# A change to a kernel

A Trainium2 kernel in raw Bass. Each change is traced through the code before it is run; then its result is given, and at the end why.

## The inputs

The reference program's inputs, by name, type and shape:

~~~text
x: float32 [8, 512, 320]
ctx_2048: float32 [8, 1601, 512]
fside_Bx4x4_0: float32 [8, 4, 4]
L0_xattn_w_q: float32 [320, 320]
L0_xattn_w_k: float32 [512, 320]
L0_xattn_w_v: float32 [512, 320]
L0_xattn_w_k_ip: float32 [512, 320]
L0_xattn_w_v_ip: float32 [512, 320]
L0_xattn_w_out: float32 [320, 320]
L0_xattn_b_out: float32 [320]
~~~

## The kernel

This version passes the check below. Parts that the changes do not touch are left out, as marked.

~~~python
import numpy as np
import concourse.bass as bass
from concourse import mybir
from contextlib import ExitStack
FP32 = mybir.dt.float32
F32R = mybir.dt.float32r
ALU = mybir.AluOpType
ACT = mybir.ActivationFunctionType
AX = mybir.AxisListType
B, S, D, C = 8, 512, 320, 512
HEADS, DH = 20, 16
TOKENS = 1601
IPT = 8
TEXT = TOKENS - IPT
KEYS = 1600
GH = 4
NG = HEADS // GH
GR = GH * DH
CT = C // 128
QT = S // 128
FULL = KEYS // 128
TAIL = KEYS - FULL * 128
TAILV = TEXT - FULL * 128
KT = FULL + 1
HALF = KEYS // 2
CHUNK = HALF // 2
QHALF = S // 2
VW = DH + 1
PARTS = 2
STACK = 3 * DH
ROWS = STACK + PARTS
SIDES = 2
SIDE = 128 // SIDES
HEADS_IN_TURN = (2, 0, 3, 1)
RING = 3
EXPS = FULL * GH + GH // 2
BLOCKS = (0, 0, 1)
Q_BLOCKS = (0, 1, 0)
LOADS = SIDES * (len(BLOCKS) + len(Q_BLOCKS))
TAIL_LOADS = SIDES * len(BLOCKS)
BANKS = 3
VISITS = FULL * GH // BANKS + 1
ROUNDS = VISITS
LEAD = 3
CHUNKS = FULL // 4
WIDE = 512
PAIRS = GH // SIDES * QT
NEGS = SIDES * PARTS * PAIRS
PROB_RING = 3
V_RING = 18
SCALE = float(DH) ** -0.5
NEG = -10000.0
GRID_W, GRID_H = 32, 16
V_EARLY = 9
V_FIRST = 11
PV_AT = {0: FULL, 2: 0, 3: 1, 4: 2, 6: 3, 7: 4, 8: 5, 10: 6, 11: 7, 12: 8, 14: 9, 15: 10, 16: 11}
NEG_AT = 14
BLOCK = 32
TURNED = HEADS * IPT // BLOCK
IP_LOADS = 128 // BLOCK * TURNED
def work_plan(first, last):
    plan = {}
    def put(g, piece, total, *turns):
        at = 0
        for v, count in turns:
            assert (g, v) not in plan
            plan[g, v] = (piece, (at, at + count, total))
            at += count
        assert at == total
# ... lines 70 to 89 left out
    put(2, ("WA",), 1, (2, 1))
    put(2, ("WB",), 1, (3, 1))
    if last:
        for t in range(QT):
            put(4, ("OUT_EARLY", t), 4, (8 + 2 * t, 2), (9 + 2 * t, 2))
    if not last:
        put(2, ("V", 0), 4, (4, 1), (5, 3))
        put(2, ("K", 5, 0), 4, (6, 1), (7, 1), (8, 2))
        put(2, ("V", 1), 4, (9, 3), (10, 1))
        put(2, ("K", 5, 1), 4, (11, 1), (12, 1), (13, 2))
        put(2, ("V", 2), 4, (15, 2), (16, 2))
        put(3, ("Q", 5), 3, (0, 3))
        put(3, ("V", 3), 4, (1, 3), (2, 1))
        put(3, ("K", 6, 0), 4, (3, 1), (4, 1), (5, 2))
# ... lines 104 to 114 left out
    return plan
def begins(turn):
    return turn is not None and turn[0] == 0
def ends(turn):
    return turn is not None and turn[1] == turn[2]
SPLITS = tuple((("Q", g + 2), ("K", g + 3, 0), ("K", g + 3, 1)) for g in range(NG))
TURN_AT = (12, 13, 14, 15)
INVERT_AT = 4
SOFTMAX_AT = (3, 5, 6, 9, 10, 11)
def work_order(first, last):
    plan, order = work_plan(first, last), {}
    for g in range(NG):
        for v in range(VISITS):
            if v == NEG_AT and not (last and g == NG - 1):
                order["NEG", g + 1] = len(order)
            piece, turn = plan.get((g, v), (None, None))
            if begins(turn):
                order[piece] = len(order)
    return order
ALL = (0, 4, 4)
HALVES = ((0, 2, 4), (2, 4, 4))
PRO_PLAN = [(p, ALL, 0) for p in (("K", 0, 0), ("K", 1, 0), ("K", 0, 1))] + [(("Q", 0), (0, 3, 3), 0), (("K", 1, 1), ALL, 0)]
PRO_PLAN += [(p, ALL, 0) for p in (("V", 0), ("V", 1), ("KIP",), ("V", 2), ("IP", 0))] + [(("Q", 1), (0, 3, 3), 0)]
TWO_PLACES = len(PRO_PLAN)
# ... lines 139 to 143 left out
PRO_ROUNDS = [(0, r) for r in range(1, ROUNDS)] + [(0, 0)] + [(1, r) for r in range(LEAD)]
SECOND_HALF = SIDES * CHUNKS * QT // BANKS + 1
PRO = [piece for piece, turn, _ in PRO_PLAN if begins(turn)]
PRO_ORDER = {p: n for n, p in enumerate(PRO)}
FIRST_WORK = len(work_order(True, False))
LOOP_WORK = len(work_order(False, False))
def tiles_at(v):
    return range(v * BANKS, min(EXPS, (v + 1) * BANKS))
def round_at(group_no, v):
    r = v + LEAD
    n = group_no + 1 + r // ROUNDS
    return (n, r % ROUNDS) if n < B * NG else (None, None)
def v_slot(b, t):
    return (b * FULL + t) % V_RING if t < FULL else V_RING
def side_of(head):
    return head // 2, head % 2
def cross_attention(nc, x, x_t, ctx_t, ctx_ip_t, boxes, grid, own_k_rows, own_v_rows, ident, w_q, w_k, w_v, w_k_ip, w_v_ip,
                    w_out, b_out, out):
    scratch_k = nc.dram_tensor("scratch_k", (RING, PARTS, GR, KEYS), FP32, kind="Internal").ap()
    scratch_q = nc.dram_tensor("scratch_q", (RING, PARTS, GR, S), FP32, kind="Internal").ap()
    scratch_r = nc.dram_tensor("scratch_r", (GH, S), FP32, kind="Internal").ap()
    ctx = ExitStack()
    with ctx:
        def sb(name, shape, dt=FP32):
            return ctx.enter_context(nc.sbuf_tensor(name, shape, dt))
        def sem(name):
            return ctx.enter_context(nc.semaphore(name))
        wq = sb("wq", [128, 3, D])
        wk = sb("wk", [128, CT, D])
        wv = sb("wv", [128, CT, D])
# ... lines 174 to 179 left out
        box = sb("box", [128, B, 4, 4])
        inside = sb("inside", [128, B, QT, 4])
        cmp = sb("cmp", [128, B, QT, 4])
        outside = sb("outside", [128, B, QT])
        mask = sb("mask", [128, B, QT, IPT])
        ctxt = sb("ctxt", [128, CT, KEYS])
        xt = sb("xt", [128, 3, S])
        xres = sb("xres", [128, QT, D])
        k_full = sb("k_full", [128, 2, CHUNK])
        k_parts = sb("k_parts", [128, PARTS, HALF])
        q_full = sb("q_full", [128, QHALF])
        q_parts = sb("q_parts", [128, PARTS, QHALF])
        k_stack = sb("k_stack", [128, RING, GH // SIDES, KEYS])
        k_tail = sb("k_tail", [128, RING, GH // SIDES, SIDES * TAIL])
        q_stack = sb("q_stack", [128, RING, GH // SIDES, S])
        v_ones = sb("v_ones", [128, V_RING + 1, HEADS * VW])
        probs = sb("probs", [128, PROB_RING, GH, S])
        probs_tail = sb("probs_tail", [128, GH // 2, S])
        tile_max = sb("tile_max", [128, PAIRS, CHUNKS + 1, SIDES])
        neg_max = sb("neg_max", [128, SIDES, PAIRS])
        neg_parts = sb("neg_parts", [128, NEGS])
        neg_rows = sb("neg_rows", [NEGS, 128])
        zero = sb("zero", [128, 1])
        o_sum = sb("o_sum", [128, S])
# ... lines 204 to 206 left out
        o_t = sb("o_t", [128, 4, S])
        kip = sb("kip", [128, NG, B * IPT])
        vip = sb("vip", [128, 3, B * IPT])
        kip_own = sb("kip_own", [128, NG, 8, IPT])
        vip_own = sb("vip_own", [128, 3, 8, IPT])
        s_ip = sb("s_ip", [128, QT, HEADS * IPT])
        p_ip = sb("p_ip", [128, QT, HEADS * IPT])
        ip_max = sb("ip_max", [128, QT, HEADS])
        ip_sum = sb("ip_sum", [128, QT, HEADS])
        p_turned = s_ip[:, :, :].rearrange("p q n -> p (q n)").rearrange("p (j t n) -> p j t n", j=TURNED, t=QT)
        early = probs[:, :, :, :].rearrange("p a h n -> p (a h n)")
        wk_ip = early[:, 0:CT * D].rearrange("p (c n) -> p c n", c=CT)
        wv_ip = early[:, CT * D:2 * CT * D].rearrange("p (c n) -> p c n", c=CT)
        ctx_ip = early[:, 2 * CT * D:2 * CT * D + CT * B * IPT].rearrange("p (c n) -> p c n", c=CT)
        exp_bank = ctx.enter_context(nc.psum_tensor("exp_bank", [128, BANKS, 512], FP32))
        max_bank = ctx.enter_context(nc.psum_tensor("max_bank", [128, BANKS, 512], FP32))
        pv_bank = ctx.enter_context(nc.psum_tensor("pv_bank", [128, 512], FP32))
        work_bank = ctx.enter_context(nc.psum_tensor("work_bank", [128, 512], FP32))
# ... lines 225 to 234 left out
        spread_inverted = sem("spread_inverted")
        consts_loaded = sem("consts_loaded")
        ctx_loaded = sem("ctx_loaded")
        x_loaded = sem("x_loaded")
        ctx_next_loaded = sem("ctx_next_loaded")
        x_next_loaded = sem("x_next_loaded")
        residual_loaded = sem("residual_loaded")
        cleared = sem("cleared")
        mask_step = sem("mask_step")
        stack_cleared = sem("stack_cleared")
        stack_end_cleared = sem("stack_end_cleared")
        k_copied = sem("k_copied")
        k_high = sem("k_high")
# ... lines 248 to 255 left out
        pv_done = sem("pv_done")
# ... lines 257 to 261 left out
        ip_turned = sem("ip_turned")
# ... lines 263 to 276 left out
        work_empty = sem("work_empty")
        out_stored = sem("out_stored")
        def work_number(b, piece, first, last):
            local = work_order(first, last)[piece]
            if first:
                return len(PRO) + local
            return b * LOOP_WORK + (len(PRO) + FIRST_WORK - LOOP_WORK + local)
        def round_place(n, r):
            return exp_bank if n == 0 and r % 2 else max_bank
        def exp_place(n, at):
            if n < B * NG - 1:
                return exp_bank[:, at % BANKS, :]
            return (max_bank if at // BANKS % 2 else exp_bank)[:, at % BANKS, :]
        def exp_turn(n, v):
            if n < B * NG - 1:
                return list(tiles_at(v))
            return [] if v % 2 else [at for u in (v, v + 1) if u < VISITS for at in tiles_at(u)]
        def piece_place(number):
            return exp_bank[:, BANKS - 1, :] if number < TWO_PLACES and number % 2 else work_bank[:, :]
        def out_place(t):
            return max_bank[:, t, 0:D] if t < BANKS else exp_bank[:, 0, 0:D]
        def batches(body):
            for b in range(B):
                body(b, b == 0, b == B - 1)
        def exact(ap):
            return ap.bitcast(F32R)
        def loads_of(n):
            return ((n // RING + 1) * LOADS - (0 if n % RING else LOADS - SIDES * len(BLOCKS))) * 16
        block = ctx.enter_context(nc.Block())
        @block.sync
        def _(sp):
            def store_k(n):
                sp.wait_ge(k_split, n * 2 + 2)
                for half in range(2):
                    sp.dma_start(scratch_k[n % RING, :, :, half * HALF:(half + 1) * HALF].rearrange("a r n -> r a n"),
                                 k_parts[half * GR:(half + 1) * GR, :, :]).then_inc(k_stored, 16)
            def store_q(n):
                sp.wait_ge(q_step, n * 2 + 2)
                for half in range(2):
                    sp.dma_start(scratch_q[n % RING, :, :, half * QHALF:(half + 1) * QHALF].rearrange("a r n -> r a n"),
                                 q_parts[half * GR:(half + 1) * GR, :, :]).then_inc(q_stored, 16)
            def slot_free(n):
                if n >= RING:
                    sp.wait_ge(scores_ready, (n - RING + 1) * EXPS)
            def k_side(n, side):
                return scratch_k[n % RING].rearrange("a (i s c) n -> s a i c n", s=SIDES, c=GH // SIDES)[side]
            def load_k(n):
                sp.wait_ge(k_stored, (n + 1) * 32)
                slot = n % RING
                for side in range(SIDES):
                    for block, part in enumerate(BLOCKS):
                        row = side * SIDE + block * DH
                        sp.dma_start(k_stack[row:row + DH, slot, :, :], k_side(n, side)[part]).then_inc(stack_loaded[slot], 16)
            def load_tail(n):
                slot = n % RING
                for side in range(SIDES):
                    for block, part in enumerate(BLOCKS):
                        row = side * SIDE + block * DH
                        sp.dma_start(k_tail[row:row + DH, slot, :, side * TAIL:(side + 1) * TAIL],
                                     k_side(n, side)[part][:, :, FULL * 128:KEYS]).then_inc(tail_loaded[slot], 16)
            def load_first_k(c):
                sp.wait_ge(k_stored, 32)
                for side in range(SIDES):
                    for block, part in enumerate(BLOCKS):
                        row = side * SIDE + block * DH
                        sp.dma_start(k_stack[row:row + DH, 0, c, :], k_side(0, side)[part][:, c, :])\
                          .then_inc(stack_loaded[0] if c else head_loaded, 16)
            def load_q(n, loaded):
                sp.wait_ge(q_stored, (n + 1) * 32)
                slot = n % RING
                for side in range(SIDES):
                    src = scratch_q[slot].rearrange("a (i s c) n -> s a i c n", s=SIDES, c=GH // SIDES)[side]
                    row = side * SIDE
                    for block, part in enumerate(Q_BLOCKS):
                        sp.dma_start(q_stack[row + block * DH:row + (block + 1) * DH, slot, :, :], src[part])\
                          .then_inc(loaded, 16)
            def load_x(b):
                sp.dma_start(xt[:, 0:2, :], x_t[b, 0:256, :].rearrange("(c p) n -> p c n", p=128)).then_inc(x_loaded, 16)
                sp.dma_start(xt[0:64, 2, :], x_t[b, 256:D, :]).then_inc(x_loaded, 16)
            def pack(group_no, g, out_done):
                sp.wait_ge(o_scaled, group_no + 1)
                if out_done is not None:
                    sp.wait_ge(work_full, out_done + 1)
                for h in range(GH):
                    row = (g % 2) * GR + h * DH
                    sp.dma_start(o_t[row:row + DH, g // 2, :], o_sum[h * 32:h * 32 + DH, :]).then_inc(o_packed, 16)
            def pack_ip(b):
                sp.wait_ge(ip_turned, (b + 1) * QT)
                for a in range(128 // BLOCK):
                    rows = slice(a * BLOCK, (a + 1) * BLOCK)
                    for j in range(TURNED - 1):
                        sp.dma_start(o_t[j * BLOCK:(j + 1) * BLOCK, 3, a * 128:(a + 1) * 128],
                                     p_turned[rows, j, :, :].rearrange("p t n -> p (t n)")).then_inc(ip_packed, 16)
                    sp.dma_start(o_t[64:96, 2, :].rearrange("p (t a n) -> p a t n", t=QT, n=BLOCK)[:, a, :, :],
                                 p_turned[rows, TURNED - 1, :, :]).then_inc(ip_packed, 16)
            def store_out(b, t, number):
                sp.wait_ge(work_empty, number + 1)
                sp.dma_start(out[b, t * 128:(t + 1) * 128, :], xres[:, t, :]).then_inc(out_stored, 16)
            def load_ctx_half(c):
                chunk = lambda a: a.rearrange("p (f c n) -> p f c n", f=2, c=2)[:, :, c, :]
                for ct in range(CT):
                    sp.dma_start(chunk(ctxt[:, ct, :]), chunk(ctx_t[0, ct * 128:(ct + 1) * 128, :]))\
                      .then_inc(ctx_loaded if c else start_loaded[ct], 16)
# ... lines 380 to 441 left out
        def _(pe):
            def strips(rows):
                return [(at, min(32, rows - at)) for at in range(0, rows, 32)]
            def k_piece(g, c, ct_range, place=work_bank):
                for ct in ct_range:
                    if g == 0 and c == 0:
                        pe.wait_ge(start_loaded[ct], 32)
                    for half in range(2):
                        keys = half * HALF + c * CHUNK
                        for at, rows in strips(GR):
                            dims = (g % NG) * GR + at
                            last = nc.tensor.matmul(place[half * GR + at:half * GR + at + rows, 0:CHUNK],
                                                    wk[:, ct, dims:dims + rows], ctxt[:, ct, keys:keys + CHUNK],
                                                    start=(ct == 0), stop=(ct == CT - 1))
                if ct_range[-1] == CT - 1:
                    last.then_inc(work_full, 1)
            def q_piece(g, ct_range, place=work_bank):
                for ct in ct_range:
                    for half in range(2):
                        for at, rows in strips(GR):
                            dims = (g % NG) * GR + at
                            last = nc.tensor.matmul(place[half * GR + at:half * GR + at + rows, 0:QHALF],
                                                    wq[:, ct, dims:dims + rows], xt[:, ct, half * QHALF:(half + 1) * QHALF],
                                                    start=(ct == 0), stop=(ct == 2))
                if ct_range[-1] == 2:
                    last.then_inc(work_full, 1)
            def ip_piece(g, q_number, kip_count, place=work_bank):
                pe.wait_ge(work_empty, q_number + 1)
                pe.wait_ge(kip_ready, kip_count)
                for n in range(2):
                    for at, rows in strips(128):
                        last = nc.tensor.matmul(place[at:at + rows, n * 64:(n + 1) * 64],
                                                q_full[:, n * 128 + at:n * 128 + at + rows],
                                                kip_own[:, g % NG, :, :].rearrange("p h t -> p (h t)"), start=True, stop=True)
                last.then_inc(work_full, 1)
            def v_piece(t, ct_range, place=work_bank):
                for ct in ct_range:
                    if t < FULL:
                        for at, rows in strips(128):
                            key = t * 128 + at
                            last = nc.tensor.matmul(place[at:at + rows, 0:D], ctxt[:, ct, key:key + rows], wv[:, ct, :],
                                                    start=(ct == 0), stop=(ct == CT - 1))
                    else:
                        for side in range(SIDES):
                            for at, rows in strips(TAILV):
                                key, row = FULL * 128 + at, side * TAIL + at
                                last = nc.tensor.matmul(place[row:row + rows, 0:D // SIDES].rearrange("p (g n) -> p g n", g=NG),
                                                        ctxt[:, ct, key:key + rows],
                                                        wv[:, ct, :].rearrange("p (g s n) -> p s g n", g=NG, s=SIDES)[:, side, :, :],
                                                        start=(ct == 0), stop=(ct == CT - 1))
                if ct_range[-1] == CT - 1:
                    last.then_inc(work_full, 1)
            def ip_or_heads(k, t, at, rows):
                first = at // BLOCK * 128 + t * BLOCK if k == 3 else t * 128 + at
                return slice(first, first + rows)
            def out_piece(t, k_range, bank=work_bank[:, 0:D], k_end=3):
                for k in k_range:
                    deep = (128, 128, 97, 128)[k]
                    for at, rows in strips(128):
                        last = nc.tensor.matmul(bank[at:at + rows, :], o_t[0:deep, k, ip_or_heads(k, t, at, rows)],
                                                wout[0:deep, k, :], start=(k == 0), stop=(k == k_end))
                if k_range[-1] == k_end:
                    last.then_inc(work_full, 1)
            def out_early(t, turn):
                for n in range(turn[0], turn[1]):
                    k = (3, 2, 0, 1)[n]
                    deep = slice(64, 97) if k == 2 else slice(0, 128)
                    for at, rows in strips(128):
                        last = nc.tensor.matmul(work_bank[at:at + rows, 0:D], o_t[deep, k, ip_or_heads(k, t, at, rows)],
                                                wout[deep, k, :], start=(n == 0), stop=(n == 3))
                if turn[1] == 4:
                    last.then_inc(work_full, 1)
            def out_end(t, bank):
                for at, rows in strips(128):
                    last = nc.tensor.matmul(bank[at:at + rows, :], o_sum[:, t * 128 + at:t * 128 + at + rows], wout_end[:, :],
                                            start=True, stop=True)
                last.then_inc(work_full, 1)
            def spread_sums():
                for h in range(GH):
                    row = h * 32 + DH
                    last = nc.tensor.matmul(work_bank[h * 32:(h + 1) * 32, :], ident_f[:, row:row + 1].to_broadcast([128, 32]),
                                            o_sum[:, :], start=True, stop=True)
                last.then_inc(spread_done, 1)
            def negative_piece(group_no):
                pe.wait_ge(neg_step, group_no * 3 + 3)
                nc.tensor.matmul(work_bank[0:NEGS, 0:128], neg_parts[:, :], ident_f[:, :], start=True, stop=True)\
                  .then_inc(work_full, 1)
            def work(b, piece, turn, first, last):
                number = lambda p: work_number(b, p, first, last)
                kind = piece[0]
                if begins(turn):
                    pe.wait_ge(work_empty, number(piece))
                if kind == "K":
                    k_piece(piece[1], piece[2], range(turn[0], turn[1]))
                elif kind == "Q":
                    if piece[1] == 5 and begins(turn):
                        pe.wait_ge(x_next_loaded, (b + 1) * 32)
                    q_piece(piece[1], range(turn[0], turn[1]))
                elif kind == "IP":
                    ip_piece(piece[1], number(("Q", piece[1])), b + (2 if piece[1] >= NG else 1))
                elif kind == "V":
                    if piece[1] == 0 and begins(turn):
                        pe.wait_ge(ctx_next_loaded, (b + 1) * CT * 16)
                    v_piece(piece[1], range(turn[0], turn[1]))
                elif kind == "OUT":
                    if piece[1] == 0 and begins(turn):
                        pe.wait_ge(o_packed, b * NG * 64)
                        pe.wait_ge(ip_packed, b * IP_LOADS * 16)
                    out_piece(piece[1], range(turn[0], turn[1]))
                elif kind == "OUT_EARLY":
# ... lines 552 to 569 left out
            def begin_round(n, r):
                if n == 0 and r == 1:
                    pe.wait_ge(head_loaded, LOADS * 16)
                if r == (0 if n else SECOND_HALF):
                    pe.wait_ge(stack_loaded[n % RING], loads_of(n))
                if n == 0:
                    taken = r - 2 if r else ROUNDS - 1
                else:
                    taken = n * ROUNDS + r
                if taken > 0:
                    pe.wait_ge(max_taken, taken)
            def begin_third(n, r):
                taken = n * (ROUNDS - 1) + r - 1 if n else r - 2
                if taken > 0:
                    pe.wait_ge(max_third_taken, taken)
            def max_tile(n, r, k):
                i, slot = (r - 1) * BANKS + k, n % RING
                side, at, chunk = i % SIDES, i // (SIDES * CHUNKS), i // SIDES % CHUNKS
                c, t = at // QT, at % QT
                stack = slice(side * SIDE, side * SIDE + STACK)
                nc.tensor.matmul(round_place(n, r)[:, k, :], exact(q_stack[stack, slot, c, t * 128:(t + 1) * 128]),
                                 exact(k_stack[stack, slot, c, chunk * WIDE:(chunk + 1) * WIDE]),
                                 start=True, stop=True).then_inc(max_scores, 1)
            def max_rest(n):
                slot = n % RING
                for at in range(PAIRS):
                    c, t = at // QT, at % QT
                    for side in range(SIDES):
                        stack = slice(side * SIDE, side * SIDE + STACK)
                        mm = nc.tensor.matmul(max_bank[:, side, at * TAIL:(at + 1) * TAIL],
                                              exact(q_stack[stack, slot, c, t * 128:(t + 1) * 128]),
                                              exact(k_stack[stack, slot, c, CHUNKS * WIDE:KEYS]), start=True, stop=True)
                        if at == PAIRS - 1:
                            mm.then_inc(max_scores, 1)
            def max_round(n, r):
                begin_round(n, r)
                if r == 0:
                    max_rest(n)
                else:
                    for k in range(BANKS - 1):
                        max_tile(n, r, k)
            def max_third(n, r):
                begin_third(n, r)
                max_tile(n, r, BANKS - 1)
            def exp_tile(n, at):
                slot, bank = n % RING, exp_place(n, at)
                if at == FULL * GH:
                    pe.wait_ge(tail_loaded[slot], (n // RING + 1) * TAIL_LOADS * 16)
                if n < B * NG - 1 or at < BANKS:
                    before = n * EXPS + at - (BANKS if at >= 2 else 2)
                else:
                    before = n * EXPS + at - 2 * BANKS
                if before >= 0:
                    pe.wait_ge(probs_ready, before + 1)
                if n == B * NG - 1 and at == BANKS:
                    pe.wait_ge(max_taken, B * NG * ROUNDS)
                    pe.wait_ge(max_third_taken, B * NG * (ROUNDS - 1))
                if at < FULL * GH:
                    kt, j = at // GH, at % GH
                    side, c = side_of(HEADS_IN_TURN[j])
                    stack = slice(side * SIDE, side * SIDE + ROWS)
                    nc.tensor.matmul(bank[:, :], exact(k_stack[stack, slot, c, kt * 128:(kt + 1) * 128]),
                                     exact(q_stack[stack, slot, c, :]), start=True, stop=True).then_inc(scores_ready, 1)
                else:
                    j = at - FULL * GH
                    nc.tensor.matmul(bank[:, :], exact(k_tail[0:SIDE + ROWS, slot, j, :]),
                                     exact(q_stack[0:SIDE + ROWS, slot, j, :]), start=True, stop=True).then_inc(scores_ready, 1)
            def pv_tile(group_no, kt):
                b, g = group_no // NG, group_no % NG
                pe.wait_ge(probs_ready, group_no * EXPS + min(EXPS, (kt + 1) * GH))
                if kt == 0:
                    pe.wait_ge(o_read, group_no)
                for h in range(GH):
                    head = g * GH + h
                    p = probs[:, kt % PROB_RING, h, :] if kt < FULL else probs_tail[:, side_of(h)[1], :]
                    last = nc.tensor.matmul(pv_bank[h * 32:h * 32 + VW, :],
                                            v_ones[:, v_slot(b, kt), head * VW:(head + 1) * VW], p,
                                            start=(kt == 0), stop=(kt == FULL))
                last.then_inc(pv_done, 1)
            def ip_keys(place):
                for g in range(NG):
                    for half in range(2):
                        for ct in range(CT):
                            last = nc.tensor.matmul(place[half * GR:(half + 1) * GR, g * 64:(g + 1) * 64],
                                                    wk_ip[:, ct, g * GR:(g + 1) * GR], ctx_ip[:, ct, :],
                                                    start=(ct == 0), stop=(ct == CT - 1))
                last.then_inc(work_full, 1)
            def ip_values(place):
                for m, rows in enumerate((128, 128, 64)):
                    for ct in range(CT):
                        last = nc.tensor.matmul(place[0:rows, m * 64:(m + 1) * 64],
                                                wv_ip[:, ct, m * 128:m * 128 + rows], ctx_ip[:, ct, :],
                                                start=(ct == 0), stop=(ct == CT - 1))
                last.then_inc(work_full, 1)
            rounds = iter(PRO_ROUNDS)
            for piece, turn, beside in PRO_PLAN:
# ... lines 666 to 670 left out
                if piece[0] == "K":
                    if piece == ("K", 0, 1):
                        pe.wait_ge(ctx_loaded, CT * 16)
                    k_piece(piece[1], piece[2], range(turn[0], turn[1]), place)
                elif piece[0] == "Q":
# ... lines 676 to 743 left out
        def _(act):
            def copy(dst, src):
                return nc.scalar.activation(dst, src, ACT.Copy)
            def k_copy(n, c, number, place=work_bank):
                act.wait_ge(work_full, number + 1)
                if n:
                    act.wait_ge(k_split, (n - 1) * 2 + c + 1)
                copy(k_full[:, c, :], place[:, 0:CHUNK]).then_inc(work_empty, 1)
            def q_copy(n, number, place=work_bank):
                act.wait_ge(work_full, number + 1)
                if n:
                    act.wait_ge(q_step, n * 2)
                copy(q_full[:, :], place[:, 0:QHALF]).then_inc(work_empty, 1)
            def v_copy(b, t, number, place=work_bank):
                act.wait_ge(work_full, number + 1)
                before = b * FULL + t - V_RING if t < FULL else (b - 1) * FULL + FULL - 1
                if before >= 0:
                    old_b, old_t = (before // FULL, before % FULL) if t < FULL else (b - 1, FULL)
                    act.wait_ge(pv_done, (old_b * NG + NG - 1) * KT + old_t + 1)
                v = v_ones[:, v_slot(b, t), :].rearrange("p (h d) -> p h d", d=VW)
                if t < FULL:
# ... lines 765 to 773 left out
            def negative_copy(group_no, number, first_group):
                act.wait_ge(work_full, number + 1)
                if not first_group:
                    act.wait_ge(neg_loaded, group_no * 32)
                rows = NEGS
                copy(neg_rows[:, :], work_bank[0:rows, 0:128]).then_inc(work_empty, 1)
                act.wait_ge(work_empty, number + 1)
                for side in range(SIDES):
                    first_row = side * SIDE + STACK
                    act.dma_start(q_stack[first_row:first_row + PARTS, group_no % RING, :, :],
                                  neg_rows[side * (rows // SIDES):(side + 1) * (rows // SIDES), :]).then_inc(neg_loaded, 16)
            def exp_tile(group_no, at):
                act.wait_ge(scores_ready, group_no * EXPS + at + 1)
                kt, j = at // GH, at % GH
                if j == 0:
                    if kt == FULL:
                        done = group_no * KT
                    elif kt >= PROB_RING:
                        done = group_no * KT + kt - PROB_RING + 1
                    else:
                        done = (group_no - 1) * KT + kt + FULL - PROB_RING + 1
                    if done > 0:
                        act.wait_ge(pv_done, done)
                dst = probs[:, kt % PROB_RING, HEADS_IN_TURN[j], :] if kt < FULL else probs_tail[:, j, :]
                nc.scalar.activation(dst, exp_place(group_no, at), ACT.Exp, scale=SCALE).then_inc(probs_ready, 1)
            def o_copy(group_no):
                act.wait_ge(pv_done, (group_no + 1) * KT)
                act.wait_ge(o_packed, group_no * 64)
                copy(o_sum[:, :], pv_bank[:, :]).then_inc(o_read, 1)
            for ct in range(CT):
                act.dma_start(wk[:, ct, :], w_k[ct * 128:(ct + 1) * 128, :]).then_inc(start_loaded[ct], 16)
            for piece in PRO:
                number = PRO_ORDER[piece]
# ... lines 807 to 811 left out
                elif piece[0] == "KIP":
                    act.wait_ge(work_full, number + 1)
                    copy(kip[:, :, :].rearrange("p g n -> p (g n)"), place[:, 0:D]).then_inc(work_empty, 1)
                elif piece[0] == "VIP":
                    act.wait_ge(work_full, number + 1)
                    copy(vip[:, 0:2, :].rearrange("p m n -> p (m n)"), place[:, 0:128])
                    copy(vip[0:64, 2, :], place[0:64, 128:192]).then_inc(work_empty, 1)
                elif piece[0] == "IP":
                    act.wait_ge(work_full, number + 1)
                    src = place[:, 0:128].rearrange("p (n f m) -> p n f m", n=2, f=2)
                    for half in range(2):
# ... lines 823 to 825 left out
                elif piece[0] == "V":
                    if piece[1] == 0:
                        act.wait_ge(cleared, 9)
                    v_copy(0, piece[1], number, place)
                elif piece[0] == "NEG":
# ... lines 831 to 864 left out
        def _(dve):
            def ip_scale(g, number):
                dve.wait_ge(work_full, number + 1)
                src = work_bank[:, 0:128].rearrange("p (n f m) -> p n f m", n=2, f=2)
                for half in range(2):
                    last = nc.vector.tensor_scalar(
                        s_ip[:, half * 2:half * 2 + 2, (g % NG) * 32:(g % NG + 1) * 32], src[:, :, half, :], SCALE, None, ALU.mult)
                last.then_inc(work_empty, 1)
# ... lines 873 to 889 left out
            def negative_parts(group_no):
                parts = neg_parts[:, :].rearrange("p (s a m) -> p s a m", s=SIDES, a=PARTS)
                dve.wait_ge(max_taken, (group_no + 1) * ROUNDS)
                dve.wait_ge(max_third_taken, (group_no + 1) * (ROUNDS - 1))
                nc.vector.reduce_max(neg_max[:, :, :], tile_max[:, :, :, :].rearrange("p q k s -> p s q k"), AX.X, negate=True)\
                  .then_inc(neg_step, 1)
                dve.wait_ge(neg_step, group_no * 3 + 1)
                nc.vector.tensor_copy(exact(parts[:, :, 0, :]), neg_max[:, :, :]).then_inc(neg_step, 1)
                dve.wait_ge(neg_step, group_no * 3 + 2)
                nc.vector.tensor_tensor(exact(parts[:, :, 1, :]), neg_max[:, :, :], parts[:, :, 0, :], ALU.subtract)\
                  .then_inc(neg_step, 1)
            def invert_sums(group_no):
                dve.wait_ge(sums_loaded, (group_no + 1) * 16)
                dve.wait_ge(recips_stored, group_no * 16)
                nc.vector.reciprocal(recips[:, :], sums[:, :]).then_inc(recips_ready, 1)
            def ip_softmax(b, step, number):
                scores = s_ip[:, :, :].rearrange("p q (h t) -> p q h t", t=IPT)
                spread = lambda a: a[:, :, :].unsqueeze(3).to_broadcast([128, QT, HEADS, IPT])
                if step == 0:
                    dve.wait_ge(work_empty, number + 1)
                    m = mask[:, b, :, :].unsqueeze(2).to_broadcast([128, QT, HEADS, IPT])
                    nc.vector.tensor_tensor(scores, scores, m, ALU.add).then_inc(ip_step, 1)
                elif step == 1:
                    dve.wait_ge(ip_step, b * 5 + 1)
                    nc.vector.reduce_max(ip_max[:, :, :], scores, AX.X).then_inc(ip_step, 1)
                elif step == 2:
                    dve.wait_ge(ip_step, b * 5 + 2)
                    nc.vector.tensor_tensor(scores, scores, spread(ip_max), ALU.subtract).then_inc(ip_step, 1)
                elif step == 3:
                    dve.wait_ge(ip_exp, b + 1)
                    nc.vector.reduce_sum(ip_sum[:, :, :], scores, AX.X).then_inc(ip_exp_sum, 1)
                elif step == 4:
                    dve.wait_ge(ip_exp_sum, b + 1)
                    nc.vector.reciprocal(ip_max[:, :, :], ip_sum[:, :, :]).then_inc(ip_step, 1)
                else:
                    dve.wait_ge(ip_step, b * 5 + 4)
                    nc.vector.tensor_tensor(p_ip[:, :, :].rearrange("p q (h t) -> p q h t", t=IPT), scores, spread(ip_max), ALU.mult)\
                      .then_inc(ip_step, 1)
            def turn_ip(b, t):
                dve.wait_ge(ip_step, b * 5 + 5)
                nc.vector.transpose(p_turned[:, :, t, :], p_ip[:, t, :].rearrange("p (j n) -> p j n", n=BLOCK)).then_inc(ip_turned, 1)
            def out_add(b, t, number, src):
                dve.wait_ge(work_full, number + 1)
                if t == 0:
                    dve.wait_ge(residual_loaded, b * 16)
                nc.vector.tensor_tensor(xres[:, t, :], src, xres[:, t, :], ALU.add)\
                  .then_inc(work_empty, 1)
            nc.vector.memset(zero[:, :], 0.0).then_inc(cleared, 1)
            nc.vector.memset(wout_end[:, :], 0.0).then_inc(wout_end_cleared, 1)
            nc.vector.memset(wq[64:128, 2, :], 0.0).then_inc(cleared, 1)
# ... lines 940 to 950 left out
            v = v_ones[:, V_RING, :].rearrange("p (g s c d) -> p g s c d", s=SIDES, c=GH // SIDES, d=VW)
            nc.vector.memset(v_ones[:, 0:V_RING, DH:HEADS * VW:VW], 1.0).then_inc(cleared, 1)
            for side in range(SIDES):
                nc.vector.memset(v[side * TAIL:side * TAIL + TAILV, :, side, :, DH], 1.0).then_inc(cleared, 1)
# ... lines 955 to 1015 left out
            def invert_end(t):
                cols = slice(t * 128, (t + 1) * 128)
                nc.vector.reciprocal(r_wide[:, cols], work_bank[:, cols]).then_inc(spread_inverted, 1)
            def scale_end(t):
                cols = slice(t * 128, (t + 1) * 128)
                dve.wait_ge(spread_inverted, t + 1)
                nc.vector.tensor_tensor(o_sum[:, cols], o_sum[:, cols], r_wide[:, cols], ALU.mult).then_inc(o_scaled, 1)
# ... lines 1023 to 1030 left out
        def _(pool):
            def split_k(n, c, number):
                pool.wait_ge(work_empty, number + 1)
                if c == 0:
                    pool.wait_ge(k_stored, n * 32)
                part = k_parts[:, :, c * CHUNK:(c + 1) * CHUNK]
                nc.gpsimd.tensor_tensor(exact(part[:, 0, :]), k_full[:, c, :], zero[:, :].to_broadcast([128, CHUNK]), ALU.add)\
                  .then_inc(k_high, 1)
                pool.wait_ge(k_high, n * 2 + c + 1)
                nc.gpsimd.tensor_tensor(exact(part[:, 1, :]), k_full[:, c, :], part[:, 0, :], ALU.subtract).then_inc(k_split, 1)
            def split_q(n, number):
                pool.wait_ge(work_empty, number + 1)
                pool.wait_ge(q_stored, n * 32)
                nc.gpsimd.tensor_tensor(exact(q_parts[:, 0, :]), q_full[:, :], zero[:, :].to_broadcast([128, QHALF]), ALU.add)\
                  .then_inc(q_step, 1)
                pool.wait_ge(q_step, n * 2 + 1)
                nc.gpsimd.tensor_tensor(exact(q_parts[:, 1, :]), q_full[:, :], q_parts[:, 0, :], ALU.subtract).then_inc(q_step, 1)
            def own_k(b):
                src = kip[:, :, b * IPT:(b + 1) * IPT].unsqueeze(2).to_broadcast([128, NG, 8, IPT])
                nc.gpsimd.tensor_tensor(kip_own[:, :, :, :], src,
                                        own_k_sb[:, :].unsqueeze(1).unsqueeze(3).to_broadcast([128, NG, 8, IPT]), ALU.mult)\
                  .then_inc(kip_ready, 1)
            def own_v(b):
                src = vip[:, :, b * IPT:(b + 1) * IPT]
                nc.gpsimd.tensor_tensor(vip_own[:, 0:2, :, :], src[:, 0:2, :].unsqueeze(2).to_broadcast([128, 2, 8, IPT]),
                                        own_v_sb[:, :].unsqueeze(1).unsqueeze(3).to_broadcast([128, 2, 8, IPT]), ALU.mult)
                nc.gpsimd.tensor_tensor(vip_own[0:64, 2, 0:GH, :], src[0:64, 2, :].unsqueeze(1).to_broadcast([64, GH, IPT]),
                                        own_v_sb[0:64, 0:GH].unsqueeze(2).to_broadcast([64, GH, IPT]), ALU.mult).then_inc(vip_ready, 1)
            def load_sums(group_no):
                pool.wait_ge(o_read, group_no + 1)
                pool.dma_start(sums[:, :], o_sum[DH:128:32, :]).then_inc(sums_loaded, 16)
            def spread_recips(group_no):
                pool.wait_ge(recips_ready, group_no + 1)
                pool.dma_start(scratch_r.rearrange("h (c n) -> (h c) n", n=GH * S // 128), recips[:, :]).then_inc(recips_stored, 16)
                pool.wait_ge(recips_stored, (group_no + 1) * 16)
                pool.dma_start(r_wide[:, :], scratch_r.unsqueeze(1).to_broadcast([GH, 32, S])).then_inc(r_wide_loaded, 16)
            def scale_o(group_no):
                pool.wait_ge(r_wide_loaded, (group_no + 1) * 16)
                nc.gpsimd.tensor_tensor(o_sum[:, :], o_sum[:, :], r_wide[:, :], ALU.mult).then_inc(o_scaled, 1)
            def load_ctx(b):
                n = (b - 1) * NG + NG // 2 + 1
                pool.wait_ge(stack_loaded[n % RING], loads_of(n))
                for c in range(CT):
                    pool.dma_start(ctxt[:, c, :], ctx_t[b, c * 128:(c + 1) * 128, :]).then_inc(ctx_next_loaded, 16)
            def load_x(b):
                pool.dma_start(xt[:, 0:2, :], x_t[b, 0:256, :].rearrange("(c p) n -> p c n", p=128)).then_inc(x_next_loaded, 16)
                pool.dma_start(xt[0:64, 2, :], x_t[b, 256:D, :]).then_inc(x_next_loaded, 16)
            pool.dma_start(own_k_sb[:, :], own_k_rows).then_inc(consts_loaded, 16)
            pool.dma_start(own_v_sb[:, :], own_v_rows).then_inc(consts_loaded, 16)
            pool.dma_start(ident_f[:, :], ident).then_inc(consts_loaded, 16)
            pool.dma_start(grid_sb[:, :, :], grid).then_inc(consts_loaded, 16)
            pool.dma_start(box[:, :, :, :].rearrange("p b m k -> p (b m k)"),
                           boxes.rearrange("b m k -> (b m k)").partition_broadcast(128)).then_inc(consts_loaded, 16)
            nc.gpsimd.memset(k_stack[SIDE + SIDE // 2:128, :, :, :], 1.0).then_inc(stack_end_cleared, 1)
            pool.wait_ge(stack_end_cleared, 1)
            pool.wait_ge(cleared, 1)
# ... lines 1087 to 1100 left out
            def body(b, first, last):
                number = lambda piece: work_number(b, piece, first, last)
                for g in range(NG):
# ... lines 1104 to 1112 left out
                        if piece[0] == "K":
                            split_k(b * NG + piece[1], piece[2], number(piece))
                        else:
                            split_q(b * NG + piece[1], number(piece))
                            if piece == ("Q", 4) and not last:
                                load_x(b + 1)
                    if len(splits) <= 1:
                        spread_recips(group_no - 1)
                    if len(splits) <= 2:
                        scale_o(group_no - 1)
                    if g == 1:
                        own_v(b)
                        if not last:
# ... lines 1126 to 1130 left out
def kernel(x, ctx_2048, fside_Bx4x4_0, L0_xattn_w_q, L0_xattn_w_k, L0_xattn_w_v, L0_xattn_w_k_ip, L0_xattn_w_v_ip,
# ... lines 1132 to 1141 left out
    def dims_first(w):
        w = np.asarray(w)
        return w.reshape(-1, NG, GH, DH).transpose(0, 1, 3, 2).reshape(w.shape)
# ... lines 1145 to 1160 left out
    for name, a in arrays.items():
        a = np.ascontiguousarray(a)
        feeds[f"in_{name}"] = a
        args.append(nc.dram_tensor(f"in_{name}", a.shape, mybir.dt.from_np(a.dtype), kind="ExternalInput").ap())
    out = nc.dram_tensor("out", (B, S, D), FP32, kind="ExternalOutput").ap()
# ... lines 1166 to 1169 left out
~~~

## The check

Each version is built for the chip and then run in the instruction-level simulator with its race detector on. The run must end, and the outputs must be finite and agree with the reference within bounds. A version can fail by a data race, a semaphore race, a deadlock, NaN or inf, wrong values, a read of memory that it has not written, or a refusal by the build. The simulator fills memory that was never written with NaN and refuses most reads of bytes that still belong to an earlier tile.

## Change 1, to the kernel above

~~~diff
--- before.py
+++ after.py
@@ -46,7 +46,7 @@
 WIDE = 512
 PAIRS = GH // SIDES * QT
 NEGS = SIDES * PARTS * PAIRS
-PROB_RING = 3
+PROB_RING = 9
 V_RING = 18
 SCALE = float(DH) ** -0.5
 NEG = -10000.0
@@ -93,8 +93,8 @@
         for t in range(QT):
             put(4, ("OUT_EARLY", t), 4, (8 + 2 * t, 2), (9 + 2 * t, 2))
     if not last:
-        put(2, ("V", 0), 4, (4, 1), (5, 3))
-        put(2, ("K", 5, 0), 4, (6, 1), (7, 1), (8, 2))
+        put(2, ("K", 5, 0), 4, (4, 1), (5, 3))
+        put(2, ("V", 0), 4, (6, 1), (7, 1), (8, 2))
         put(2, ("V", 1), 4, (9, 3), (10, 1))
         put(2, ("K", 5, 1), 4, (11, 1), (12, 1), (13, 2))
         put(2, ("V", 2), 4, (15, 2), (16, 2))
@@ -183,6 +183,8 @@
         outside = sb("outside", [128, B, QT])
         mask = sb("mask", [128, B, QT, IPT])
         ctxt = sb("ctxt", [128, CT, KEYS])
+        ctx_parts = sb("ctx_parts", [128, PARTS, KEYS])
+        wv_parts = sb("wv_parts", [128, PARTS, D])
         xt = sb("xt", [128, 3, S])
         xres = sb("xres", [128, QT, D])
         k_full = sb("k_full", [128, 2, CHUNK])
@@ -193,8 +195,7 @@
         k_tail = sb("k_tail", [128, RING, GH // SIDES, SIDES * TAIL])
         q_stack = sb("q_stack", [128, RING, GH // SIDES, S])
         v_ones = sb("v_ones", [128, V_RING + 1, HEADS * VW])
-        probs = sb("probs", [128, PROB_RING, GH, S])
-        probs_tail = sb("probs_tail", [128, GH // 2, S])
+        probs = sb("probs", [128, PROB_RING, S])
         tile_max = sb("tile_max", [128, PAIRS, CHUNKS + 1, SIDES])
         neg_max = sb("neg_max", [128, SIDES, PAIRS])
         neg_parts = sb("neg_parts", [128, NEGS])
@@ -210,11 +211,10 @@
         kip_own = sb("kip_own", [128, NG, 8, IPT])
         vip_own = sb("vip_own", [128, 3, 8, IPT])
         s_ip = sb("s_ip", [128, QT, HEADS * IPT])
-        p_ip = sb("p_ip", [128, QT, HEADS * IPT])
         ip_max = sb("ip_max", [128, QT, HEADS])
         ip_sum = sb("ip_sum", [128, QT, HEADS])
         p_turned = s_ip[:, :, :].rearrange("p q n -> p (q n)").rearrange("p (j t n) -> p j t n", j=TURNED, t=QT)
-        early = probs[:, :, :, :].rearrange("p a h n -> p (a h n)")
+        early = probs[:, :, :].rearrange("p a n -> p (a n)")
         wk_ip = early[:, 0:CT * D].rearrange("p (c n) -> p c n", c=CT)
         wv_ip = early[:, CT * D:2 * CT * D].rearrange("p (c n) -> p c n", c=CT)
         ctx_ip = early[:, 2 * CT * D:2 * CT * D + CT * B * IPT].rearrange("p (c n) -> p c n", c=CT)
@@ -238,6 +238,8 @@
         x_loaded = sem("x_loaded")
         ctx_next_loaded = sem("ctx_next_loaded")
         x_next_loaded = sem("x_next_loaded")
+        ctx_high = sem("ctx_high")
+        ctx_split = sem("ctx_split")
         residual_loaded = sem("residual_loaded")
         cleared = sem("cleared")
         mask_step = sem("mask_step")
@@ -291,6 +293,11 @@
             if n < B * NG - 1:
                 return list(tiles_at(v))
             return [] if v % 2 else [at for u in (v, v + 1) if u < VISITS for at in tiles_at(u)]
+        def probs_place(n, at):
+            return probs[:, (n * EXPS + at) % PROB_RING, :]
+        def pv_of(tile):
+            n, at = tile // EXPS, tile % EXPS
+            return n * KT + at // GH + 1
         def piece_place(number):
             return exp_bank[:, BANKS - 1, :] if number < TWO_PLACES and number % 2 else work_bank[:, :]
         def out_place(t):
@@ -474,9 +481,13 @@
                                                 q_full[:, n * 128 + at:n * 128 + at + rows],
                                                 kip_own[:, g % NG, :, :].rearrange("p h t -> p (h t)"), start=True, stop=True)
                 last.then_inc(work_full, 1)
-            def v_piece(t, ct_range, place=work_bank):
+            def v_piece(t, ct_range, place=work_bank, parts=False):
                 for ct in ct_range:
-                    if t < FULL:
+                    if parts and ct == CT - 1 and t < FULL:
+                        for a, b in ((0, 0), (0, 1), (1, 0)):
+                            last = nc.tensor.matmul(place[:, 0:D], exact(ctx_parts[:, a, t * 128:(t + 1) * 128]),
+                                                    exact(wv_parts[:, b, :]), start=False, stop=(a == 1))
+                    elif t < FULL:
                         for at, rows in strips(128):
                             key = t * 128 + at
                             last = nc.tensor.matmul(place[at:at + rows, 0:D], ctxt[:, ct, key:key + rows], wv[:, ct, :],
@@ -542,7 +553,10 @@
                 elif kind == "V":
                     if piece[1] == 0 and begins(turn):
                         pe.wait_ge(ctx_next_loaded, (b + 1) * CT * 16)
-                    v_piece(piece[1], range(turn[0], turn[1]))
+                    parts = not first or piece[1] < V_EARLY
+                    if parts and ends(turn) and piece[1] == 0:
+                        pe.wait_ge(ctx_split, b + 1)
+                    v_piece(piece[1], range(turn[0], turn[1]), work_bank, parts)
                 elif kind == "OUT":
                     if piece[1] == 0 and begins(turn):
                         pe.wait_ge(o_packed, b * NG * 64)
@@ -641,7 +655,7 @@
                     pe.wait_ge(o_read, group_no)
                 for h in range(GH):
                     head = g * GH + h
-                    p = probs[:, kt % PROB_RING, h, :] if kt < FULL else probs_tail[:, side_of(h)[1], :]
+                    p = probs_place(group_no, kt * GH + (HEADS_IN_TURN.index(h) if kt < FULL else side_of(h)[1]))
                     last = nc.tensor.matmul(pv_bank[h * 32:h * 32 + VW, :],
                                             v_ones[:, v_slot(b, kt), head * VW:(head + 1) * VW], p,
                                             start=(kt == 0), stop=(kt == FULL))
@@ -784,17 +798,10 @@
                                   neg_rows[side * (rows // SIDES):(side + 1) * (rows // SIDES), :]).then_inc(neg_loaded, 16)
             def exp_tile(group_no, at):
                 act.wait_ge(scores_ready, group_no * EXPS + at + 1)
-                kt, j = at // GH, at % GH
-                if j == 0:
-                    if kt == FULL:
-                        done = group_no * KT
-                    elif kt >= PROB_RING:
-                        done = group_no * KT + kt - PROB_RING + 1
-                    else:
-                        done = (group_no - 1) * KT + kt + FULL - PROB_RING + 1
-                    if done > 0:
-                        act.wait_ge(pv_done, done)
-                dst = probs[:, kt % PROB_RING, HEADS_IN_TURN[j], :] if kt < FULL else probs_tail[:, j, :]
+                tile = group_no * EXPS + at - PROB_RING
+                if tile >= 0 and (tile == 0 or pv_of(tile) != pv_of(tile - 1)):
+                    act.wait_ge(pv_done, pv_of(tile))
+                dst = probs_place(group_no, at)
                 nc.scalar.activation(dst, exp_place(group_no, at), ACT.Exp, scale=SCALE).then_inc(probs_ready, 1)
             def o_copy(group_no):
                 act.wait_ge(pv_done, (group_no + 1) * KT)
@@ -923,11 +930,11 @@
                     nc.vector.reciprocal(ip_max[:, :, :], ip_sum[:, :, :]).then_inc(ip_step, 1)
                 else:
                     dve.wait_ge(ip_step, b * 5 + 4)
-                    nc.vector.tensor_tensor(p_ip[:, :, :].rearrange("p q (h t) -> p q h t", t=IPT), scores, spread(ip_max), ALU.mult)\
+                    nc.vector.tensor_tensor(s_ip[:, :, :].rearrange("p q (h t) -> p q h t", t=IPT), scores, spread(ip_max), ALU.mult)\
                       .then_inc(ip_step, 1)
             def turn_ip(b, t):
                 dve.wait_ge(ip_step, b * 5 + 5)
-                nc.vector.transpose(p_turned[:, :, t, :], p_ip[:, t, :].rearrange("p (j n) -> p j n", n=BLOCK)).then_inc(ip_turned, 1)
+                nc.vector.transpose(p_turned[:, :, t, :], s_ip[:, t, :].rearrange("p (j n) -> p j n", n=BLOCK)).then_inc(ip_turned, 1)
             def out_add(b, t, number, src):
                 dve.wait_ge(work_full, number + 1)
                 if t == 0:
@@ -1076,6 +1083,15 @@
                 pool.dma_start(xt[:, 0:2, :], x_t[b, 0:256, :].rearrange("(c p) n -> p c n", p=128)).then_inc(x_next_loaded, 16)
                 pool.dma_start(xt[0:64, 2, :], x_t[b, 256:D, :]).then_inc(x_next_loaded, 16)
             pool.dma_start(own_k_sb[:, :], own_k_rows).then_inc(consts_loaded, 16)
+            def split(parts, whole, n):
+                nc.gpsimd.tensor_tensor(exact(parts[:, 0, :]), whole, zero[:, :].to_broadcast(whole.shape), ALU.add).then_inc(ctx_high, 1)
+                pool.wait_ge(ctx_high, n)
+                return nc.gpsimd.tensor_tensor(exact(parts[:, 1, :]), whole, parts[:, 0, :], ALU.subtract)
+            def split_ctx(b):
+                if b == 1:
+                    split(wv_parts, wv[:, CT - 1, :], 1)
+                pool.wait_ge(ctx_next_loaded, b * CT * 16)
+                split(ctx_parts, ctxt[:, CT - 1, :], b + 1).then_inc(ctx_split, 1)
             pool.dma_start(own_v_sb[:, :], own_v_rows).then_inc(consts_loaded, 16)
             pool.dma_start(ident_f[:, :], ident).then_inc(consts_loaded, 16)
             pool.dma_start(grid_sb[:, :, :], grid).then_inc(consts_loaded, 16)
@@ -1116,6 +1132,7 @@
                             split_q(b * NG + piece[1], number(piece))
                             if piece == ("Q", 4) and not last:
                                 load_x(b + 1)
+                                split_ctx(b + 1)
                     if len(splits) <= 1:
                         spread_recips(group_no - 1)
                     if len(splits) <= 2:
~~~

### Trace

1. Hunks in order.
 - `PROB_RING` goes 3 to 9. In the plan for g=2, `("K", 5, 0)` moves to visits 4 and 5, and `("V", 0)` to visits 6 to 8.
 - SBUF: `ctx_parts` and `wv_parts` are new. `probs` becomes [128, 9, 512]. `probs_tail` and `p_ip` go away. `early` is now a view of the smaller `probs`.
 - Semaphores `ctx_high` and `ctx_split` are new, as are the helpers `probs_place` and `pv_of`.
 - `v_piece` gets an F32R form for ct=3, accumulating into `work_bank`. `work` waits on `ctx_split` for V 0.
 - `pv_tile` and ACT's `exp_tile` use the tile ring.
 - Softmax step 5 and `turn_ip` use `s_ip` where `p_ip` stood.
 - Pool gains `split` and `split_ctx`.

2. Space. `probs` shrinks by 1536 elements, `probs_tail` by 1024 and `p_ip` by 640. The additions are 3200 and 640. The net is +640 elements, 2560 bytes per partition. Some allocations are in left-out lines, so no total can be formed. `early` needs 2*4*320 + 4*64 = 2816 elements, and `probs` has 4608, so the view fits.

3. Ring of nine tiles. Tile n*50+at goes to slot (n*50+at)%9, and `pv_tile` uses the same formula with `HEADS_IN_TURN.index(h)`. For the tail, kt*GH is 48 and `side_of(h)[1]` is 0 or 1, which matches at=48 and 49.
 - First trip: group 0, tiles 0 to 8, tile < 0, no wait needed.
 - Tile 9 frees tile 0: `pv_of(0)` = 1, wait `pv_done` >= 1. Tiles 10 to 12 need the same count, and tile 13 waits for 2.
 - Group 1, at=7 replaces tile 48: `pv_of` = 13. At=9 replaces tile 50: `pv_of` = 13+0+1 = 14.
 Overwrites are therefore ordered by the last matmul of each PV tile, and matmuls complete in program order, as the Trainium skill's TensorE page states.

4. Can this ring deadlock? In a normal visit v, the last exponential is tile 3v+2, which needs the PV of tile 3v-7. At v=3 that is kt 0 (PV at visit 2), at v=8 kt 4 (visit 7), at v=16 tile 49 needs kt 10 (visit 15). Each is from an earlier visit. In the last group, six tiles go at once: at v=4 tile 17 needs tile 8, kt 2, whose PV is in visit 4 itself. PE's own wait for tile 17 is tile 11's exponential, which needs kt 0 only, so PE can reach that PV. Where ACT puts `o_copy` is left out, so nothing more can be said of the `o_read` edge.

5. V parts. `split` writes part 0, then waits on `ctx_high` before reading it. The first call counts 1 for `wv_parts`, `split_ctx(1)` counts 2, and `split_ctx(2)` counts 3, matching n = b+1. The last ct of V 0 waits `ctx_split >= b + 1`, and `split_ctx(b + 1)` supplies the (b+1)-th increment. Pool reads only SBUF. Matmul outputs are 320 fp32 in one bank, with `start=False` after ct=0 cleared each quadrant's bits, so the accumulation continues. This closes.

6. The swapped pieces. `load_ctx(b)` on Pool issues `pool.dma_start(ctxt[:, c, :], ctx_t[b, ...]).then_inc(ctx_next_loaded, 16)`, four DMAs, 64 per batch. Which reader waits for them? In `work`, the wait is under `kind == "V"` with `piece[1] == 0 and begins(turn)`: `pe.wait_ge(ctx_next_loaded, (b + 1) * CT * 16)`. Before the change V 0 began at g=2, v=4, the first piece shown to use the next batch's `ctxt`, and K 5 at v=6 came behind it.
 After the change, at g=2, v=4, turn (0, 1, 4), the kind is "K". The branch runs `pe.wait_ge(work_empty, number(piece))` and `k_piece(5, 0, range(0, 1))`. Inside, `if g == 0 and c == 0` is false, so there is no load wait. The matmuls read `ctxt[:, 0, 0:400]` and `ctxt[:, 0, 800:1200]`. Visit 5 reads ct 1 to 3. The wait for 64 comes only at visit 6.

7. Does another edge cover K 5? `work_empty` only says that earlier work pieces were copied out: WA, WB and those before. Those come from evacuations, none of which is shown waiting on `ctx_next_loaded`. `split_ctx` on Pool does wait on it, but its result `ctx_split` is awaited on PE only at the end of V 0, visit 8. `k_copy` for K 5 comes after the matmuls. `x_next_loaded` is for `xt` only. The load starts after `stack_loaded` of group b*NG+3 and, on Pool, after the splits of K 4, which together put the writes behind old reads but not in front of the new ones. So for b=0 four DMAs write `ctxt` while PE reads it, with nothing ordering them. Even if the DMA lands early, no wait establishes it; the Trainium skill's DMA page makes the full semaphore count the proof that data landed. This is a race at every batch but the last.

8. `s_ip` in place. Step 5 writes `s_ip` elementwise from itself, which is harmless. `turn_ip(b, t)` is different: `p_turned` is a view of `s_ip` laid out (j t n). With t=0 it reads 0..159 and writes 0..31, 128..159, 256..287, 384..415 and 512..543. Turn t=1 then reads 160..319, of which 256..287 were just overwritten. The values for t=1, j=3 are destroyed before being read. Turns t=2 and 3 read clobbered blocks too (384..415 and 512..543). So the image-prompt part of the output would be wrong as well. There is also no wait inside `turn_ip` for the earlier transpose, only `ip_step >= b*5+5`; whether the omitted lines between visits 12 and 13 order the two is not visible.

9. Weighing. The first fault met is in batch 0, g=2, v=4: K 5 reads `ctxt` without the wait that now sits behind it in V 0. It is missing on every schedule, and the race detector should see the DMA write and matmul read unordered. The aliasing in `turn_ip` is certain too, but shows as wrong numbers at the end, or as a second race. The ring and V parts hold on the printed lines. The forecast is a data race on `ctxt`.

Verdict before the run: it fails with a data race (chance of passing: 3 in 100).

### Result

The version failed with a data race.

~~~text
RaceCondition: Single-core race (core 0)
READ(ctxt) without proper synchronization with prior op WRITE(ctxt) that updates ctx_next_loaded to 16, but this READ only waited on ctx_next_loaded >= 0. The prior op is SDMA packets on SWDGE queue 0 (qPoolDynamic) engines 0,1,2,3,4,5,6,7,8,9,10,11,12,13,14,15 (#11 on engine 0).
Prior Instruction I-26314 :  PL DMACopy wait:S[stack_loaded0]>=288 out=[dt.float32@ctxt_set:[[6400, 128], [1, 1600]]] in=[dt.float32@in_ctx_t_set+819200:[[1600, 128], [1, 1600]]] queue=qPoolDynamic mode=Copy oob_is_err=True cce_op=AluOpType.bypass single_packet=False ant_dge_precooked=False  update:S[ctx_next_loaded]+=16
Current Instruction I-2953 :  PE Matmult wait:S[work_empty]>=40 out=[dt.float32@work_bank_set:[[512, 32], [1, 400]]] in=[dt.float32@ctxt_set:[[6400, 128], [1, 400]], dt.float32@wk_set:[[1280, 128], [1, 32]]] start_tensor_calc=True stop_tensor_calc=False tile_size=(128, 32) tile_position=(0, 0) 
~~~

## Trying a fix

Steps 6 and 7 found it: I-2953 is K 5's first matmul, waiting only `work_empty` >= 40, while I-26314 is `load_ctx`. The K branch needs the 64-per-batch wait. Step 8's `turn_ip` overwrite must go too: turning blocks in place needs no `p_ip`.

~~~diff
--- before.py
+++ after.py
@@ -214,5 +214,5 @@
         ip_max = sb("ip_max", [128, QT, HEADS])
         ip_sum = sb("ip_sum", [128, QT, HEADS])
-        p_turned = s_ip[:, :, :].rearrange("p q n -> p (q n)").rearrange("p (j t n) -> p j t n", j=TURNED, t=QT)
+        p_turned = s_ip[:, :, :].rearrange("p t (j n) -> p j t n", j=TURNED)
         early = probs[:, :, :].rearrange("p a n -> p (a n)")
         wk_ip = early[:, 0:CT * D].rearrange("p (c n) -> p c n", c=CT)
@@ -373,6 +373,6 @@
                     rows = slice(a * BLOCK, (a + 1) * BLOCK)
                     for j in range(TURNED - 1):
-                        sp.dma_start(o_t[j * BLOCK:(j + 1) * BLOCK, 3, a * 128:(a + 1) * 128],
-                                     p_turned[rows, j, :, :].rearrange("p t n -> p (t n)")).then_inc(ip_packed, 16)
+                        sp.dma_start(o_t[j * BLOCK:(j + 1) * BLOCK, 3, a * 128:(a + 1) * 128].rearrange("p (t n) -> p t n", t=QT),
+                                     p_turned[rows, j, :, :]).then_inc(ip_packed, 16)
                     sp.dma_start(o_t[64:96, 2, :].rearrange("p (t a n) -> p a t n", t=QT, n=BLOCK)[:, a, :, :],
                                  p_turned[rows, TURNED - 1, :, :]).then_inc(ip_packed, 16)
@@ -544,4 +544,6 @@
                     pe.wait_ge(work_empty, number(piece))
                 if kind == "K":
+                    if piece == ("K", 5, 0) and begins(turn):
+                        pe.wait_ge(ctx_next_loaded, (b + 1) * CT * 16)
                     k_piece(piece[1], piece[2], range(turn[0], turn[1]))
                 elif kind == "Q":
~~~

K 5 now waits at visit 4, where V 0 waited before the change, so no new wait cycle follows. Each `turn_ip` now writes exactly the 160 columns it reads, and `pack_ip` keeps its values and DMA count; no space is added. The risks are the in-place transpose, and a deadlock in the last group, where tile 9 needs kt 0 in the same visit and the place of `o_copy` is left out. A pass is likelier than not. Chance of passing: 72 in 100.

The patched version stopped with an error in the simulator.

~~~text
RuntimeError: this transposing instruction writes a block's results over that block's input or a later one's, which is refused. Write the output to bytes that the input does not cover.
~~~

### A second try, on top of the first

The first try's wait left no race on `ctxt` in this message, which shows its patch for step 8 fell short: the simulator refuses this transpose, which writes a block's results over its own or a later block's input. With that `p_turned`, `turn_ip` read `s_ip[:, t, :]` and wrote the same 160 columns. The message asks for outputs outside the input. One spare row of 160 gives that without the 640 of `p_ip`: the scores keep rows 0 to 3 and `p_turned` is rows 1 to 4. Turning image-row 3 first writes row 4; then 2 writes row 3, 1 writes row 2 and 0 writes row 1, each already read. Waiting for `ip_turned` orders each turn behind the previous one. `pack_ip` waits for all four, so reversing them keeps its count.

~~~diff
--- before.py
+++ after.py
@@ -211,8 +211,9 @@
         kip_own = sb("kip_own", [128, NG, 8, IPT])
         vip_own = sb("vip_own", [128, 3, 8, IPT])
-        s_ip = sb("s_ip", [128, QT, HEADS * IPT])
+        ip_rows = sb("ip_rows", [128, QT + 1, HEADS * IPT])
+        s_ip = ip_rows[:, 0:QT, :]
         ip_max = sb("ip_max", [128, QT, HEADS])
         ip_sum = sb("ip_sum", [128, QT, HEADS])
-        p_turned = s_ip[:, :, :].rearrange("p t (j n) -> p j t n", j=TURNED)
+        p_turned = ip_rows[:, 1:QT + 1, :].rearrange("p t (j n) -> p j t n", j=TURNED)
         early = probs[:, :, :].rearrange("p a n -> p (a n)")
         wk_ip = early[:, 0:CT * D].rearrange("p (c n) -> p c n", c=CT)
@@ -937,5 +938,7 @@
             def turn_ip(b, t):
                 dve.wait_ge(ip_step, b * 5 + 5)
-                nc.vector.transpose(p_turned[:, :, t, :], s_ip[:, t, :].rearrange("p (j n) -> p j n", n=BLOCK)).then_inc(ip_turned, 1)
+                dve.wait_ge(ip_turned, b * QT + t)
+                row = QT - 1 - t
+                nc.vector.transpose(p_turned[:, :, row, :], s_ip[:, row, :].rearrange("p (j n) -> p j n", n=BLOCK)).then_inc(ip_turned, 1)
             def out_add(b, t, number, src):
                 dve.wait_ge(work_full, number + 1)
~~~

Input row r and output row r + 1 never overlap, and each output lands on a row already turned, so the refusal and the overwrite both go. The cost is 160 elements, 640 bytes per partition; no total can be checked in full. The wait assumes that the left-out calls pass t as 0, 1, 2, 3, which `TURN_AT` makes likely; another order would deadlock. The last group's ring remains untested, but a pass is likely. Chance of passing: 77 in 100.

The patched version passed the check.

The pass bears out both patches together: the wait before K 5, and the spare row with the reversed turns, cure the two faults. No hunk was tested alone, and the patched version was not run on a chip. No run shown has the turns of change 1 with only the wait added, so their fault is read from the code. The spare row costs 640 bytes per partition of the 2560 that the removal of `p_ip` had saved.

"each output lands on a row already turned" is false for the first turn, which writes the spare row 4. The order of t was a guess at left-out lines.

## Why change 1 failed

A read of a loaded buffer must be ordered behind the DMAs that write the bytes it reads; a wait for their full count does that, and where several DMAs in flight share one semaphore, as here, that is the count of all of them; the rule that the full count, and no part of it, means that the data has landed is from the Trainium skill's DMA page. Before the change V 0's wait, ahead in PE's stream, covered K 5 too. A chip would be exposed: the matmul could read the old or partly loaded context.

The second rule is the simulator's, as its message puts it for this instruction: a transposing instruction may not write a block's results over that block's input or a later block's. `p_ip` kept source and result apart.

The trace in hindsight. The forecast of a data race was right, and steps 6 and 7 decided it: the wait stays with V 0, K 5 moves ahead of it, and no other awaited semaphore covers the load.

Step 8 named the second fault, but looked for it between turns and step 9 expected wrong numbers or a second race. The overlap is already inside t=0: block 1's output goes to 128..159, which is block 4's input. Once the turns were made in place, the simulator refused the instruction itself. The patched version keeps `p_ip` out and turns into a row that the input does not cover.

Steps 3 to 5 raised no fault, and the patched version, which keeps the ring and the parts, is consistent with that in the simulator. Step 4's open point, the place of `o_copy`, brought no deadlock.

To carry over. When pieces are reordered in a work plan, list each semaphore wait tied to one piece's identity and check that the piece now issued first on that engine, among all readers of the loaded buffer, still has it or is ordered behind the load in another way. When a scratch buffer is removed, check that no instruction now writes over input still to be read, and that no transpose writes over its own block's input.
